# A change to a kernel

A Trainium2 kernel in raw Bass. Each change is traced through the code before it is run; then its result is given, and at the end why.

## The inputs

From the reference program:

~~~python
kernel_name = 'mk_gnn_ffn_d1_gnn_r8_95a2b8'
~~~

The reference program's inputs, by name, type and shape:

~~~text
x: float32 [12500, 256]
src: int32 [200000]
dst: int32 [200000]
edge_weight: float32 [200000]
L0_gnn_eps: float32 [1]
L0_gnn_W1: float32 [256, 256]
L0_gnn_b1: float32 [256]
L0_gnn_g1: float32 [256]
L0_gnn_be1: float32 [256]
L0_gnn_W2: float32 [256, 256]
L0_gnn_b2: float32 [256]
L0_gnn_g2: float32 [256]
L0_gnn_be2: float32 [256]
L0_ffn_W1: float32 [256, 1024]
L0_ffn_b1: float32 [1024]
L0_ffn_Wg: float32 [1024, 8]
L0_ffn_bg: float32 [8]
L0_ffn_Wd: float32 [8, 1024, 256]
L0_ffn_bd: float32 [8, 256]
~~~

## The kernel

This version passes the check below. Parts that the changes do not touch are left out, as marked.

~~~python
from contextlib import ExitStack
import concourse.bass as bass
from concourse import mybir
F32 = mybir.dt.float32
BF16 = mybir.dt.bfloat16
I32 = mybir.dt.int32
ALU = mybir.AluOpType
ACT = mybir.ActivationFunctionType
AX = mybir.AxisListType
P = 128
N = 12500
E = 200000
D = 256
DH = D // P
HID = 1024
KC = HID // P
NE = 8
EPS = 1e-5
CH = 4
CN = CH * P
NCH = -(-N // CN)
NPAD = NCH * CN
LAST = NCH - 1
# ... lines 24 to 32 left out
EGROUPS = ECOLS // G
PAIRS = -(-ETILES // (2 * G))
GROUPS = 2 * PAIRS
FULL_BLOCKS = E // (P * P)
REST = E - FULL_BLOCKS * P * P
REST_ROWS = REST // P
REST_LAST = REST % P
BN_COLS = 500
BN_N = N // BN_COLS
CAP = -(-(N + 2 * (P - 1)) // 8) * 8
PAIRS_E = NE // 2
NOWHERE = PAIRS_E * CAP
# ... lines 45 to 55 stand in the diff
    def __init__(self, eng, sem):
        self.eng, self.sem, self.n = eng, sem, 0
    def restart(self):
        self.eng.sem_clear(self.sem)
        self.n = 0
    def link(self, ins):
# ... lines 62 to 67 stand in the diff
    def sb(self, name, shape, dt=F32):
        return self.ctx.enter_context(self.nc.sbuf_tensor(f"{self.phase}_{name}", shape, dt))
    def ps(self, name, shape, dt=F32):
        return self.ctx.enter_context(self.nc.psum_tensor(f"{self.phase}_{name}", shape, dt))
    def sem(self, name):
        return self.ctx.enter_context(self.nc.semaphore(f"{self.phase}_{name}"))
def prepare(nc, c, x, src, dst, weight, gnn_eps, table, accs, halves, edge_cols, bases, flag):
    with ExitStack() as ctx:
        m = Memory(nc, ctx, "prep")
        xt = m.sb("xt", [P, 2, CH, D])
        xn = m.sb("xn", [P, 2, CH, D])
        own = m.sb("own", [P, 2, CH, D])
        stats = m.sb("stats", [P, CH, 6])
        mv = m.sb("mv", [P, 2, CH, 2])
        var = m.sb("var", [P, CH, 1])
        std = m.sb("std", [P, 2, CH, 1])
        rstd = m.sb("rstd", [P, CH, 1])
# ... lines 85 to 101 left out
        rev = m.sb("rev", [P, NE], I32)
        turned = m.ps("turned", [P, 2048])
        turned2 = m.ps("turned2", [P, 2048])
        x_in = [m.sem(f"x_in{s}") for s in range(2)]
# ... lines 106 to 110 left out
        consts = m.sem("consts")
        iotas = m.sem("iotas")
        var_ready = m.sem("var_ready")
        std_ready = m.sem("std_ready")
# ... lines 115 to 126 left out
        steps_sem = m.sem("steps")
        def chunk(t, i):
            return t[ds(i * CN, CN), :].rearrange("(j p) f -> p j f", p=P)
        def blocks(a):
            return a[0:FULL_BLOCKS * P * P].rearrange("(b q e) -> q b e", q=P, e=P)
        with nc.Block() as block:
            @block.sync
            def _(sp):
# ... lines 135 to 143 left out
                def load(i, s):
                    sp.dma_start(xt[:, s, :, :], chunk(x, i)).then_inc(x_in[s], 16)
# ... lines 146 to 152 left out
                full = (N - LAST * CN) // P
                part = (N - LAST * CN) % P
                sp.dma_start(xt[:, 0, 0:full, :],
                             x[LAST * CN:LAST * CN + full * P, :].rearrange("(j p) f -> p j f", p=P)).then_inc(x_in[0], 16)
                sp.dma_start(xt[0:part, 0, full, :], x[N - part:N, :]).then_inc(x_in[0], 16)
                sp.wait_ge(zero_set, 1)
                for t in accs[1:]:
                    sp.dma_start(t.rearrange("(p r) f -> p (r f)", p=P).rearrange("p (z w) -> p z w", z=ZRUNS),
                                 zeros[:].unsqueeze(1).to_broadcast([P, ZRUNS, ROWS * D // P // ZRUNS])).then_inc(zero_out, 16)
                for t in (table, accs[0]):
                    sp.dma_start(t[NPAD:ROWS, :], zeros[:, 0:D]).then_inc(zero_out, 16)
                sp.wait_ge(half_ready, 2)
                for h, half in enumerate((nhi, nlo)):
                    sp.dma_start(halves[h:h + 1, :].rearrange("o (b q e) -> (o q) b e", q=P, e=P),
                                 half[:, :, :]).then_inc(half_out, 16)
# ... lines 168 to 170 left out
            def _(pool):
# ... lines 172 to 178 left out
                pool.iota(rev[:], [[-1, NE]], base=NE, channel_multiplier=0).then_inc(iotas, 1)
            @block.scalar
            def _(act):
                act.wait_ge(consts, 1)
                def turn(i, s, before):
                    act.wait_ge(var_ready, i + 1)
                    act.activation(std[:, s], var[:], ACT.Sqrt).then_inc(std_ready, 1)
                    act.wait_ge(xn_ready, i + 1)
                    act.dma_start(chunk(table, i), xn[:, s]).then_inc(xn_out[s], 16)
                    if not isinstance(i, int) or i >= 2:
                        act.wait_ge(own_out[s], 16 * before)
                    act.activation(own[:, s], xn[:, s], ACT.Identity, scale=eps1[:, 0:1]).then_inc(own_ready, 1)
                    act.wait_ge(own_ready, i + 1)
                    act.dma_start(chunk(accs[0], i), own[:, s]).then_inc(own_out[s], 16)
# ... lines 193 to 198 left out
                for s in range(2):
                    act.wait_ge(xn_out[s], 16 * (LAST // 2 + 1 - s))
                    act.wait_ge(own_out[s], 16 * (LAST // 2 + 1 - s))
            @block.vector
            def _(dve):
# ... lines 204 to 215 left out
                dve.tensor_scalar(eps1[:], eps_in[:], 1.0, None, ALU.add).then_inc(consts, 1)
                dve.memset(c.joins[0:2, :], 1.0).then_inc(steps_sem, 1)
                dve.wait_ge(steps_sem, 1)
                dve.memset(c.joins[0:1, :], float(P)).then_inc(steps_sem, 1)
# ... lines 220 to 224 left out
                dve.sem_inc(half_ready, 1)
                steps.link(dve.tensor_scalar(nhalf[:], nsrc[:], P - 1, None, ALU.bitwise_and))
                steps.link(dve.tensor_copy(nlo[:], nhalf[:]))
                dve.sem_inc(half_ready, 1)
                dve.tensor_copy(nf[:], nsrc[:]).then_inc(flat_ready, 1)
                dve.tensor_copy(ng[:], ndst[:]).then_inc(flat_ready, 1)
                def turn(i, s, before):
                    steps.restart()
                    dve.wait_ge(x_in[s], 16 * (before + 1) if not isinstance(i, int) or i < LAST else 16 * (before + 2))
# ... lines 234 to 239 left out
                    dve.tensor_scalar(var[:], mv[:, s, :, 1:2], EPS, None, ALU.add).then_inc(var_ready, 1)
                    dve.wait_ge(std_ready, i + 1)
                    steps.link(dve.reciprocal(rstd[:], std[:, s]))
                    if not isinstance(i, int) or i >= 2:
                        dve.wait_ge(xn_out[s], 16 * before)
# ... lines 245 to 254 left out
                dve.wait_ge(xn_ready, LAST)
                dve.memset(xt[:, 0], 0.0).then_inc(slot_set, 1)
# ... lines 257 to 262 left out
                dve.sem_inc(turned_free, 1)
# ... lines 264 to 267 left out
                first = turned2[:, 0:EGROUPS]
# ... lines 269 to 282 left out
                dve.tensor_reduce(bad1[:], bad[:].rearrange("p g t -> p (g t)"), AX.X, ALU.add).then_inc(bad_ready, 1)
# ... lines 284 to 287 left out
            def _(pe):
                def turn(to, a):
# ... lines 290 to 303 left out
def add_edges(nc, c, table, accs, halves, edge_cols, bases, flag):
    with ExitStack() as ctx:
# ... lines 306 to 334 left out
        pool_turn = m.sem("pool_turn")
        act_turn = m.sem("act_turn")
        sp_turn = m.sem("sp_turn")
        steps_sem = m.sem("steps")
        QUADS = G // 2
        PER = G // STREAMS
        def later(i, by):
            return not isinstance(i, int) or i >= by
# ... lines 343 to 348 left out
        with nc.Block() as block:
            @block.sync
            def _(sp):
# ... lines 352 to 372 left out
            def _(pool):
                general = pool.value_load(flag[0:1, 0:1], min_val=0, max_val=1)
                def gather(i, s):
# ... lines 376 to 379 left out
                    for t in range(G):
                        pool.indirect_dma_start(
                            out=gathered[:, s, t, :], out_offset=None, in_=table[:, :],
                            in_offset=bass.IndirectOffsetOnAxis(ap=node[:, s, t:t + 1], axis=0),
                        ).then_inc(gather_in, 16)
                def group(i, s, fast):
                    if not fast:
                        gather(i, s)
                    for t in range(G):
# ... lines 389 to 395 left out
                        pool.indirect_dma_start(
                            out=accs[t % STREAMS][:, :],
                            out_offset=bass.IndirectOffsetOnAxis(ap=target[:, s, t:t + 1], axis=0),
# ... lines 399 to 407 left out
            def _(dve):
# ... lines 409 to 445 left out
            def _(pe):
# ... lines 447 to 499 left out
            def _(act):
# ... lines 501 to 506 left out
                def group_sums(i, s):
                    for q in range(QUADS):
# ... lines 509 to 512 left out
                        act.activation(sums[:, s, 2 * q:2 * q + 2, :], ps_sums[:, q, :, :], ACT.Copy).then_inc(sums_ready, 1)
# ... lines 514 to 526 left out
        self.ident = m.sb("ident", [P, P])
        self.before = m.sb("before", [P, P])
        self.after = m.sb("after", [P, P], BF16)
# ... lines 530 to 532 left out
        self.rev = m.sb("rev", [P, NE])
        self.ones = m.sb("ones", [P, P])
        self.ones16 = m.sb("ones16", [P, P], BF16)
        self.joins = m.sb("joins", [2, P], BF16)
def linear(nc, c, accs, w1, b1, g1, be1, w2, b2, g2, be2, hid, scale, shift):
    with ExitStack() as ctx:
# ... lines 539 to 541 left out
        w_sb = m.sb("w_sb", [P, 2, DH, D])
        vec = m.sb("vec", [P, 2, 3, DH])
        stats = m.sb("stats", [P, DH, BN_N, 6])
        mv = m.sb("mv", [P, DH, 2])
        std = m.sb("std", [P, DH])
# ... lines 547 to 549 left out
        ps_t = m.ps("ps_t", [P, 2, DH, CN])
        ps_h = m.ps("ps_h", [P, 2, DH, CN])
        params_in = m.sem("params_in")
# ... lines 553 to 559 left out
        var_ready = m.sem("var_ready")
        std_ready = m.sem("std_ready")
        norm_ready = m.sem("norm_ready")
        act_turn = m.sem("act_turn")
        dve_turn = m.sem("dve_turn")
        sp_turn = m.sem("sp_turn")
        steps_sem = m.sem("steps")
        def columns(i):
            return hid[:, :, ds(i * CN, CN)]
        def all_chunks(eng, chunk):
            chunk(0, 0, 0)
            chunk(1, 1, 0)
            with eng.Fori(1, LAST // 2, 1) as i:
                chunk(2 * i, 0, i)
                chunk(2 * i + 1, 1, i)
            chunk(LAST, 0, LAST // 2)
        def second(i):
            return not isinstance(i, int) or i >= 2
        with nc.Block() as block:
            @block.sync
            def _(sp):
                for a, (w, vs) in enumerate(((w1, (b1, g1, be1)), (w2, (b2, g2, be2)))):
                    sp.dma_start(w_sb[:, a, :, :], w.rearrange("(k p) o -> p k o", p=P)).then_inc(params_in, 16)
                    for b, v in enumerate(vs):
                        for h in range(DH):
                            sp.dma_start(vec[:, a, b, h:h + 1], v[h * P:(h + 1) * P].rearrange("(p o) -> p o", o=1)).then_inc(params_in, 16)
                def chunk(i, s, before):
                    if second(i):
                        sp.wait_ge(turned, i - 1)
                        sp.sem_inc(sp_turn, 1)
                    for k in range(STREAMS):
                        sp.dma_start(parts[:, s, k, :, :],
                                     accs[k][ds(i * CN, CN), :].rearrange("(j p) f -> p j f", p=P)).then_inc(parts_in[s], 16)
                all_chunks(sp, chunk)
            @block.gpsimd
            def _(pool):
                def chunk(i, s, before):
                    pool.wait_ge(parts_in[s], 16 * STREAMS * (before + 1))
                    pool.tensor_tensor(parts[:, s, 2], parts[:, s, 2], parts[:, s, 3], ALU.add).then_inc(half_sum, 1)
                all_chunks(pool, chunk)
            @block.vector
            def _(dve):
                steps = Steps(dve, steps_sem)
                def records(i, base):
                    dve.wait_ge(hid_ready, DH * (base + i + 1))
                    dve.sem_inc(dve_turn, 1)
# ... lines 606 to 608 left out
                def chunk1(i, s, before):
                    steps.restart()
                    dve.wait_ge(parts_in[s], 16 * STREAMS * (before + 1))
# ... lines 612 to 617 left out
                def affine(a, sc, sh, base):
# ... lines 619 to 623 left out
                    dve.tensor_scalar(tmp[:], mv[:, :, 1], EPS, None, ALU.add).then_inc(var_ready, 1)
                    dve.wait_ge(std_ready, a + 1)
# ... lines 626 to 629 left out
                    dve.sem_inc(norm_ready, 1)
                dve.wait_ge(params_in, 16 * 2 * (1 + 3 * DH))
                all_chunks(dve, chunk1)
                affine(0, sc1, sh1, 0)
                dve.wait_ge(hid_ready, DH * NCH)
# ... lines 635 to 638 left out
            def _(pe):
                pe.wait_ge(params_in, 16 * 2 * (1 + 3 * DH))
                def turn(i, s):
# ... lines 642 to 673 left out
            def _(act):
                act.wait_ge(params_in, 16 * 2 * (1 + 3 * DH))
                def keep_turned(i, s):
# ... lines 677 to 679 left out
                    act.activation(hT[:, s], ps_t[:, s], ACT.Copy).then_inc(hT_ready, 1)
                def keep_hidden(i, s, a, base):
                    for o in range(DH):
                        act.wait_ge(hid_done, DH * (base + i) + o + 1)
                        act.sem_inc(act_turn, 1)
                        act.activation(hid[:, o, ds(i * CN, CN)], ps_h[:, s, o, :], ACT.Identity,
                                       bias=vec[:, a, 0, o:o + 1]).then_inc(hid_ready, 1)
                def norm(i, s):
                    act.wait_ge(hid_done, DH * (NCH + i - 1))
                    act.sem_inc(act_turn, 1)
# ... lines 690 to 704 left out
                act.wait_ge(var_ready, 1)
                act.activation(std[:], tmp[:], ACT.Sqrt).then_inc(std_ready, 1)
                act.wait_ge(norm_ready, 1)
                norm(0, 1)
                with act.Fori(0, LAST // 2, 1) as i:
                    norm(2 * i + 1, 0)
                    keep_hidden(2 * i, 1, 1, NCH)
                    norm(2 * i + 2, 1)
                    keep_hidden(2 * i + 1, 0, 1, NCH)
                keep_hidden(LAST, 1, 1, NCH)
                act.wait_ge(var_ready, 2)
                act.activation(std[:], tmp[:], ACT.Sqrt).then_inc(std_ready, 1)
def gate(nc, c, x, w1, b1, wg, bg, hid, scale, shift, regions, ends):
    with ExitStack() as ctx:
        m = Memory(nc, ctx, "gate")
        w_sb = m.sb("w_sb", [P, DH, HID])
        wg_sb = m.sb("wg_sb", [P, KC, NE])
        b_sb = m.sb("b_sb", [P, KC])
# ... lines 723 to 741 stand in the diff
        token = m.sb("token", [P, CH])
        token_i = m.sb("token_i", [P, CH], I32)
        real = m.sb("real", [P, CH])
        stray = m.sb("stray", [P, CH])
        first = m.sb("first", [P, NE])
        first_i = m.sb("first_i", [P, NE], I32)
        sign_i = m.sb("sign_i", [P, NE], I32)
# ... lines 749 to 768 stand in the diff
        h_done = m.sem("h_done")
        h_ready = m.sem("h_ready")
# ... lines 771 to 926 stand in the diff
                    for j in range(CH):
# ... lines 928 to 976 stand in the diff
        b_sb = m.sb("b_sb", [P, NE, D])
        none = m.sb("none", [P, PAY])
        tile_i = m.sb("tile_i", [P, TTILES], I32)
        tile_f = m.sb("tile_f", [P, TTILES])
        past = m.sb("past", [P, TTILES])
        row = m.sb("row", [P, TTILES])
        expert = m.sb("expert", [P, TTILES])
        row_i = m.sb("row_i", [P, TTILES], I32)
        expert_i = m.sb("expert_i", [P, TTILES], I32)
        first = m.sb("first", [P, NE], I32)
        ntiles = m.sb("ntiles", [P, NE], I32)
        ntiles_f = m.sb("ntiles_f", [P, NE])
        cum = m.sb("cum", [P, NE])
# ... lines 990 to 996 stand in the diff
        ps_t = m.ps("ps_t", [P, 2, KC, P])
        ps_y = m.ps("ps_y", [P, 2, 512])
        w_in = m.sem("w_in")
        iotas = m.sem("iotas")
# ... lines 1001 to 1009 stand in the diff
        pool_turn = m.sem("pool_turn")
# ... lines 1011 to 1018 stand in the diff
                tile(u, u, 0)
            with eng.Fori(1, FULL, 1) as i:
                for u in range(U):
                    tile(U * i + u, u, i)
            for u in range(TTILES - U * FULL):
                tile(U * FULL + u, u, FULL)
        def later(i, by):
            return not isinstance(i, int) or i >= by
        with nc.Block() as block:
            @block.sync
            def _(sp):
                sp.wait_ge(none_set, 1)
                for e in range(NE):
                    end = sp.value_load(ends[0:1, e:e + 1], min_val=0, max_val=NOWHERE - P)
                    sp.dma_start(regions[ds(end, P), :], none[:]).then_inc(none_out, 16)
                sp.dma_start(regions[NOWHERE:NOWHERE + P, :], none[:]).then_inc(none_out, 16)
                sp.dma_start(b_sb[:].rearrange("p e f -> p (e f)"), bd.rearrange("e f -> (e f)").partition_broadcast(P)).then_inc(w_in, 16)
                for e in range(NE):
                    sp.dma_start(w_sb[:, e, :, :], wd[e].rearrange("(k p) o -> p k o", p=P)).then_inc(w_in, 16)
# ... lines 1038 to 1048 stand in the diff
                pool.iota(tile_i[:], [[1, TTILES]], base=0, channel_multiplier=0).then_inc(iotas, 1)
                pool.iota(first[:], [[CAP, PAIRS_E], [CAP - P, 2]], base=0, channel_multiplier=0).then_inc(iotas, 1)
                pool.iota(sign_i[:], [[0, PAIRS_E], [-2, 2]], base=1, channel_multiplier=0).then_inc(iotas, 1)
                def tile(i, u, turn):
                    pool.wait_ge(res_ready, i + 1)
                    pool.sem_inc(pool_turn, 1)
                    pool.indirect_dma_start(
                        out=out[:, :], out_offset=bass.IndirectOffsetOnAxis(ap=token[:, u % 2, :], axis=0),
                        in_=res[:, u % 2, :], in_offset=None, bounds_check=N - 1, oob_is_err=False,
                    ).then_inc(out_done[u % 2], 16)
                all_tiles(pool, tile)
                pool.wait_ge(out_done[0], 16 * ((TTILES + 1) // 2))
                pool.wait_ge(out_done[1], 16 * (TTILES // 2))
            @block.scalar
            def _(act):
                def tile(i, u, turn):
                    s = u % 2
                    act.wait_ge(turned, i + 1)
# ... lines 1067 to 1072 stand in the diff
                steps = Steps(dve, steps_sem)
                steps.link(dve.memset(none[:], 0.0))
                dve.memset(none[:, PAY_TOKEN:PAY_TOKEN + 1], float(NO_TOKEN)).then_inc(none_set, 1)
                dve.wait_ge(iotas, 3)
                steps.link(dve.tensor_copy(sign[:], sign_i[:]))
                steps.link(dve.tensor_copy(tile_f[:], tile_i[:]))
                steps.link(dve.tensor_tensor(cum[:], ends[:], first[:], ALU.subtract))
                steps.link(dve.tensor_tensor(cum[:], cum[:], sign[:], ALU.mult))
                steps.link(dve.tensor_scalar(cum[:], cum[:], float(P - 1), None, ALU.add))
                steps.link(dve.tensor_copy(ntiles[:], cum[:]))
                steps.link(dve.tensor_scalar(ntiles[:], ntiles[:], 7, None, ALU.arith_shift_right))
# ... lines 1084 to 1094 left out
                for e in range(NE):
# ... lines 1096 to 1098 left out
                    steps.link(dve.tensor_tensor(row[:], row[:], past[:], ALU.add))
                steps.link(dve.tensor_copy(row_i[:], row[:]))
                steps.link(dve.tensor_scalar(expert_i[:], expert[:], float(NE - 1), None, ALU.min))
                dve.sem_inc(table_ready, 1)
                dve.wait_ge(w_in, 16 * (NE + 1))
                dve.sem_inc(dve_turn, 1)
                def tile(i, u, turn):
                    s = u % 2
                    steps.restart()
                    e = dve.value_load(expert_i[0:1, ds(i, 1)], min_val=0, max_val=NE - 1)
                    dve.wait_ge(y_done, i + 1)
                    if later(i, 2):
# ... lines 1111 to 1119 stand in the diff
                pe.wait_ge(table_ready, 1)
# ... lines 1121 to 1131 stand in the diff
                    pe.wait_ge(hT_ready, i + 1)
                    if later(i, 2):
                        pe.wait_ge(res_ready, i - 1)
                    for k in range(KC):
                        ins = pe.matmul(ps_y[:, s, 0:D], hT[:, s, k, :], w_sb[:, ds(e, 1), k, :].rearrange("p o f -> p (o f)"),
                                        start=(k == 0), stop=(k == KC - 1))
                    ins.then_inc(y_done, 1)
                turn_tile(0, 0, 0)
                for u in range(1, U):
                    turn_tile(u, u, 0)
# ... lines 1142 to 1150 left out
def gnn_ffn(nc, x, src, dst, edge_weight, gnn_eps, gnn_w1, gnn_b1, gnn_g1, gnn_be1, gnn_w2, gnn_b2, gnn_g2, gnn_be2,
# ... lines 1152 to 1155 left out
    regions = nc.dram_tensor("regions", [REGION_ROWS, PAY], F32).ap()
# ... lines 1157 to 1190 left out
~~~

## The check

Each version is built for the chip and then run in the instruction-level simulator with its race detector on. The run must end, and the outputs must be finite and agree with the reference within bounds. A version can fail by a data race, a semaphore race, a deadlock, NaN or inf, wrong values, a read of memory that it has not written, or a refusal by the build. The simulator fills memory that was never written with NaN and refuses most reads of bytes that still belong to an earlier tile.

## Change 1, to the kernel above

~~~diff
--- before.py
+++ after.py
@@ -45,11 +45,14 @@
 STRAY = NOWHERE + P
 REGION_ROWS = STRAY + CN
 PAY_X = HID
-PAY_PROB = HID + D
-PAY_TOKEN = PAY_PROB + 1
-PAY = PAY_PROB + 4
+PAY_GATE = HID + D
+PAY_TOKEN = PAY_GATE + NE
+PAY = PAY_TOKEN + 4
 NO_TOKEN = 1 << 20
 TTILES = N // P + NE
+COUNT_AT = 2
+PLACE_AT = 3
+XN_AT = 6
 def ds(start, size):
     return bass.ds(start, size)
 class Steps:
@@ -62,6 +65,15 @@
         self.n += 1
         ins.then_inc(self.sem, 1)
         self.eng.wait_ge(self.sem, self.n)
+ROOT_GUESS = float(0x5F3759DF)
+def inverse_root(dve, steps, v, root, work, variance):
+    steps.link(dve.tensor_scalar(v, variance, EPS, None, ALU.add))
+    steps.link(dve.tensor_scalar(root.bitcast(I32), v.bitcast(I32), 1, None, ALU.arith_shift_right))
+    steps.link(dve.tensor_scalar(root.bitcast(I32), root.bitcast(I32), -1.0, ROOT_GUESS, ALU.mult, ALU.add))
+    for _ in range(3):
+        steps.link(dve.scalar_tensor_tensor(work, root, -0.5, root, ALU.mult, ALU.mult))
+        steps.link(dve.tensor_tensor(work, work, v, ALU.mult))
+        steps.link(dve.scalar_tensor_tensor(root, work, 1.5, root, ALU.add, ALU.mult))
 class Memory:
     def __init__(self, nc, ctx, phase):
         self.nc, self.ctx, self.phase = nc, ctx, phase
@@ -723,19 +735,18 @@
         bg_sb = m.sb("bg_sb", [P, NE])
         out2 = m.sb("out2", [P, DH, CN])
         xt = m.sb("xt", [P, CH, D])
+        x2 = m.sb("x2", [P, 2, CH, D])
         xn = m.sb("xn", [P, CH, D])
-        xnT = m.sb("xnT", [P, DH, CN])
+        xnT = m.sb("xnT", [P, 2, DH, CN])
         act_h = m.sb("act_h", [P, KC, CN])
-        pay = m.sb("pay", [P, CH, PAY])
+        pay = m.sb("pay", [P, 2, CH, PAY])
         stats = m.sb("stats", [P, CH, 6])
         mv = m.sb("mv", [P, CH, 2])
+        rstd = m.sb("rstd", [P, CH, 1])
         var = m.sb("var", [P, CH, 1])
-        std = m.sb("std", [P, CH, 1])
-        rstd = m.sb("rstd", [P, CH, 1])
+        half = m.sb("half", [P, CH])
         logit = m.sb("logit", [P, CH, NE])
         best = m.sb("best", [P, CH])
-        expd = m.sb("expd", [P, CH, NE])
-        total = m.sb("total", [P, CH])
         key = m.sb("key", [P, CH, NE])
         chosen = m.sb("chosen", [P, CH, NE])
         chosen16 = m.sb("chosen16", [P, CH, NE], BF16)
@@ -749,20 +760,20 @@
         sign = m.sb("sign", [P, NE])
         place = m.sb("place", [P, CH, NE])
         where = m.sb("where", [P, CH])
-        where_i = m.sb("where_i", [P, CH], I32)
+        where_i = m.sb("where_i", [P, 2, CH], I32)
         ps_x = m.ps("ps_x", [P, CH, D])
         ps_h = m.ps("ps_h", [P, 2, CN])
         ps_b = m.ps("ps_b", [P, 2, CH, P])
-        ps_g = m.ps("ps_g", [P, CH, NE])
-        ps_p = m.ps("ps_p", [P, CH + 1, NE])
+        ps_g = m.ps("ps_g", [P, 512])
+        ps_p = m.ps("ps_p", [P, 512])
+        ps_gate = ps_g[:, 0:CH * NE].rearrange("p (j e) -> p j e", e=NE)
+        ps_place = ps_p[:, 0:(CH + 1) * NE].rearrange("p (j e) -> p j e", e=NE)
         params_in = m.sem("params_in")
         iotas = m.sem("iotas")
-        consts = m.sem("consts")
         x_in = m.sem("x_in")
         out2_ready = m.sem("out2_ready")
         turned_back = m.sem("turned_back")
-        var_ready = m.sem("var_ready")
-        std_ready = m.sem("std_ready")
+        moments_ready = m.sem("moments_ready")
         xn_ready = m.sem("xn_ready")
         xn_turned = m.sem("xn_turned")
         xnT_ready = m.sem("xnT_ready")
@@ -771,156 +782,191 @@
         back_done = m.sem("back_done")
         back_ready = m.sem("back_ready")
         logit_done = m.sem("logit_done")
-        logit_ready = m.sem("logit_ready")
-        exp_ready = m.sem("exp_ready")
         chosen_ready = m.sem("chosen_ready")
         place_done = m.sem("place_done")
-        pay_ready = m.sem("pay_ready")
-        sent = m.sem("sent")
+        where_ready = m.sem("where_ready")
+        x2_copied = m.sem("x2_copied")
+        sent = [m.sem(f"sent{s}") for s in range(2)]
         act_turn = m.sem("act_turn")
         pool_turn = m.sem("pool_turn")
         steps_sem = m.sem("steps")
         PARAMS = 3 + KC
         def all_chunks(eng, chunk):
-            chunk(0)
-            with eng.Fori(1, LAST, 1) as i:
-                chunk(i)
-            chunk(LAST)
-        def later(i):
-            return not isinstance(i, int) or i >= 1
+            chunk(0, 0, 0)
+            chunk(1, 1, 0)
+            with eng.Fori(1, LAST // 2, 1) as i:
+                chunk(2 * i, 0, i)
+                chunk(2 * i + 1, 1, i)
+            chunk(LAST, 0, LAST // 2)
+        def later(i, by=1):
+            return not isinstance(i, int) or i >= by
+        def is_last(i):
+            return isinstance(i, int) and i == LAST
         with nc.Block() as block:
             @block.sync
             def _(sp):
+                def load(i):
+                    if later(i):
+                        sp.wait_ge(moments_ready, i)
+                    sp.dma_start(xt[:, 0, :], x[ds(i * CN, P), :]).then_inc(x_in, 16)
+                    if is_last(i):
+                        part = N - LAST * CN - P
+                        sp.dma_start(xt[0:part, 1, :], x[N - part:N, :]).then_inc(x_in, 16)
+                    else:
+                        sp.dma_start(xt[:, 1:CH, :], x[ds(i * CN + P, CN - P), :].rearrange("(j p) f -> p j f", p=P)).then_inc(x_in, 16)
+                load(0)
                 sp.dma_start(w_sb[:], w1.rearrange("(k p) o -> p k o", p=P)).then_inc(params_in, 16)
                 sp.dma_start(wg_sb[:], wg.rearrange("(k p) o -> p k o", p=P)).then_inc(params_in, 16)
                 sp.dma_start(bg_sb[:], bg.partition_broadcast(P)).then_inc(params_in, 16)
                 for k in range(KC):
                     sp.dma_start(b_sb[:, k:k + 1], b1[k * P:(k + 1) * P].rearrange("(p o) -> p o", o=1)).then_inc(params_in, 16)
-                def chunk(i):
-                    if later(i):
-                        sp.wait_ge(var_ready, i)
-                    if isinstance(i, int) and i == LAST:
-                        full, part = divmod(N - LAST * CN, P)
-                        sp.dma_start(xt[:, 0:full, :],
-                                     x[LAST * CN:LAST * CN + full * P, :].rearrange("(j p) f -> p j f", p=P)).then_inc(x_in, 16)
-                        sp.dma_start(xt[0:part, full, :], x[N - part:N, :]).then_inc(x_in, 16)
-                    else:
-                        sp.dma_start(xt[:], x[ds(i * CN, CN), :].rearrange("(j p) f -> p j f", p=P)).then_inc(x_in, 16)
-                all_chunks(sp, chunk)
+                load(1)
+                with sp.Fori(2, LAST, 1) as i:
+                    load(i)
+                load(LAST)
             @block.gpsimd
             def _(pool):
                 pool.iota(token_i[:], [[P, CH]], base=0, channel_multiplier=1).then_inc(iotas, 1)
                 pool.iota(first_i[:], [[CAP, PAIRS_E], [CAP - 1, 2]], base=0, channel_multiplier=0).then_inc(iotas, 1)
                 pool.iota(sign_i[:], [[0, PAIRS_E], [-2, 2]], base=1, channel_multiplier=0).then_inc(iotas, 1)
-                def chunk(i):
-                    pool.wait_ge(pay_ready, i + 1)
-                    pool.wait_ge(back_ready, KC * (i + 1))
+                def send(i, s):
+                    pool.wait_ge(where_ready, i + 1)
+                    pool.wait_ge(x2_copied, i + 1)
                     pool.sem_inc(pool_turn, 1)
                     for j in range(CH):
                         pool.indirect_dma_start(
                             out=regions[:, :],
-                            out_offset=bass.IndirectOffsetOnAxis(ap=where_i[:, j:j + 1], axis=0),
-                            in_=pay[:, j, :], in_offset=None,
-                        ).then_inc(sent, 16)
+                            out_offset=bass.IndirectOffsetOnAxis(ap=where_i[:, s, j:j + 1], axis=0),
+                            in_=pay[:, s, j, :], in_offset=None,
+                        ).then_inc(sent[s], 16)
+                def chunk(i, s, before):
+                    if later(i):
+                        send(i - 1, 1 - s)
+                    if later(i, 2):
+                        pool.wait_ge(sent[s], 16 * CH * before)
+                    pool.wait_ge(moments_ready, i + 1)
+                    pool.sem_inc(pool_turn, 1)
+                    pool.tensor_copy(pay[:, s, :, PAY_X:PAY_X + D], x2[:, s]).then_inc(x2_copied, 1)
                 all_chunks(pool, chunk)
-                pool.wait_ge(sent, 16 * CH * NCH)
+                send(LAST, 0)
+                for s in range(2):
+                    pool.wait_ge(sent[s], 16 * CH * (LAST // 2 + 1 - s))
             @block.scalar
             def _(act):
                 act.wait_ge(params_in, 16 * PARAMS)
-                act.wait_ge(consts, 1)
-                def chunk(i):
+                def second_output(i):
                     if later(i):
                         act.wait_ge(turned_back, i)
-                    act.sem_inc(act_turn, 1)
+                        act.sem_inc(act_turn, 1)
                     for k in range(DH):
                         ins = act.activation(out2[:, k, :], hid[:, k, ds(i * CN, CN)], ACT.Relu,
                                              scale=scale[:, k:k + 1], bias=shift[:, k:k + 1])
                     ins.then_inc(out2_ready, 1)
-                    act.wait_ge(var_ready, i + 1)
-                    act.activation(std[:], var[:], ACT.Sqrt).then_inc(std_ready, 1)
+                def keep_xnT(i, s):
                     act.wait_ge(xn_turned, i + 1)
-                    act.activation(xnT[:], ps_x[:].rearrange("p c f -> p (c f)").rearrange("p (k n) -> p k n", k=DH), ACT.Copy).then_inc(xnT_ready, 1)
+                    act.activation(xnT[:, s], ps_x[:].rearrange("p c f -> p (c f)").rearrange("p (k n) -> p k n", k=DH),
+                                   ACT.Copy).then_inc(xnT_ready, 1)
+                def chunk(i, s, before):
+                    if not is_last(i):
+                        second_output(i + 1)
                     for k in range(KC):
                         act.wait_ge(h_done, KC * i + k + 1)
-                        if k == 0 and later(i):
-                            act.wait_ge(logit_done, i)
-                            act.wait_ge(back_done, KC * i)
                         act.activation(act_h[:, k, :], ps_h[:, k % 2, :], ACT.Gelu, bias=b_sb[:, k:k + 1]).then_inc(h_ready, 1)
-                    act.wait_ge(logit_ready, i + 1)
-                    act.activation(expd[:], logit[:], ACT.Exp).then_inc(exp_ready, 1)
+                        if k == XN_AT and not is_last(i):
+                            keep_xnT(i + 1, 1 - s)
+                second_output(0)
+                keep_xnT(0, 0)
                 all_chunks(act, chunk)
             @block.vector
             def _(dve):
                 steps = Steps(dve, steps_sem)
-                dve.memset(pay[:, :, PAY_TOKEN:PAY], 0.0)
+                dve.memset(pay[:, :, :, PAY_TOKEN:PAY], 0.0)
                 dve.wait_ge(iotas, 3)
                 steps.link(dve.tensor_copy(sign[:], sign_i[:]))
                 steps.link(dve.tensor_copy(token[:], token_i[:]))
                 steps.link(dve.tensor_scalar(stray[:], token[:], float(STRAY), None, ALU.add))
                 steps.link(dve.tensor_copy(first[:], first_i[:]))
-                dve.wait_ge(params_in, 16 * PARAMS)
-                dve.sem_inc(consts, 1)
-                def chunk(i):
-                    steps.restart()
-                    if isinstance(i, int) and i == LAST:
-                        dve.wait_ge(x_in, 16 * (LAST + 2))
-                    else:
-                        dve.wait_ge(x_in, 16 * (i + 1))
+                wide = [P, CH, NE]
+                def residual(i, s):
+                    dve.wait_ge(x_in, 32 * (i + 1))
                     dve.wait_ge(turned_back, i + 1)
-                    if later(i):
-                        dve.wait_ge(sent, 16 * CH * i)
-                    steps.link(dve.tensor_tensor(pay[:, :, PAY_X:PAY_X + D], xt[:], ps_x[:], ALU.add))
+                    if later(i, 2):
+                        dve.wait_ge(x2_copied, i - 1)
+                    steps.link(dve.tensor_tensor(x2[:, s], xt[:], ps_x[:], ALU.add))
                     for j in range(CH):
-                        ins = dve.bn_stats(stats[:, j, :], pay[:, j, PAY_X:PAY_X + D])
+                        ins = dve.bn_stats(stats[:, j, :], x2[:, s, j, :])
                     steps.link(ins)
                     for j in range(CH):
                         ins = dve.bn_aggr(mv[:, j, :], stats[:, j, :])
                     steps.link(ins)
-                    dve.tensor_scalar(var[:], mv[:, :, 1:2], EPS, None, ALU.add).then_inc(var_ready, 1)
-                    dve.wait_ge(std_ready, i + 1)
-                    steps.link(dve.reciprocal(rstd[:], std[:]))
+                    dve.sem_inc(moments_ready, 1)
+                    inverse_root(dve, steps, var[:, :, 0], rstd[:, :, 0], half[:], mv[:, :, 1])
+                def normalise(i, s):
+                    if later(i):
+                        dve.wait_ge(xn_turned, i)
                     for j in range(CH):
-                        ins = dve.tensor_scalar(xn[:, j, :], pay[:, j, PAY_X:PAY_X + D], mv[:, j, 0:1],
+                        ins = dve.tensor_scalar(xn[:, j, :], x2[:, s, j, :], mv[:, j, 0:1],
                                                 rstd[:, j, 0:1], ALU.subtract, ALU.mult)
                     ins.then_inc(xn_ready, 1)
+                def keep_back(i, s, k, before):
+                    if k == 0 and later(i, 2):
+                        dve.wait_ge(sent[s], 16 * CH * before)
+                    dve.wait_ge(back_done, KC * i + k + 1)
+                    dve.tensor_copy(pay[:, s, :, k * P:(k + 1) * P], ps_b[:, k % 2, :, :]).then_inc(back_ready, 1)
+                def choose(i, s):
+                    gates = pay[:, s, :, PAY_GATE:PAY_GATE + NE]
+                    dve.wait_ge(logit_done, i + 1)
+                    steps.link(dve.tensor_tensor(logit[:], ps_gate, bg_sb[:].unsqueeze(1).to_broadcast(wide), ALU.add))
+                    steps.link(dve.tensor_reduce(best[:], logit[:], AX.X, ALU.max))
+                    steps.link(dve.tensor_tensor(gates, logit[:], best[:].unsqueeze(2).to_broadcast(wide), ALU.subtract))
+                    dve.tensor_copy(pay[:, s, :, PAY_TOKEN], token[:])
+                    steps.link(dve.scalar_tensor_tensor(key[:], gates, 0.0, c.rev[:].unsqueeze(1).to_broadcast(wide),
+                                                        ALU.is_ge, ALU.mult))
+                    steps.link(dve.tensor_reduce(best[:], key[:], AX.X, ALU.max))
+                    steps.link(dve.tensor_tensor(chosen[:], key[:], best[:].unsqueeze(2).to_broadcast(wide), ALU.is_equal))
+                    if is_last(i):
+                        steps.link(dve.tensor_scalar(real[:], token[:], float(N), None, ALU.is_lt))
+                        steps.link(dve.tensor_tensor(chosen[:], chosen[:], real[:].unsqueeze(2).to_broadcast(wide), ALU.mult))
+                    dve.tensor_tensor(chosen16[:], chosen[:], sign[:].unsqueeze(1).to_broadcast(wide), ALU.mult).then_inc(chosen_ready, 1)
+                    steps.link(dve.tensor_scalar(token[:], token[:], float(CN), None, ALU.add))
+                def find_places(i, s):
+                    dve.wait_ge(place_done, i + 1)
+                    steps.link(dve.tensor_tensor(place[:], ps_place[:, 0:CH, :], first[:].unsqueeze(1).to_broadcast(wide), ALU.add))
+                    steps.link(dve.tensor_tensor(place[:], place[:], chosen[:], ALU.mult))
+                    if is_last(i):
+                        steps.link(dve.tensor_reduce(where[:], place[:], AX.X, ALU.add))
+                        steps.link(dve.tensor_scalar(real[:], real[:], -1.0, 1.0, ALU.mult, ALU.add))
+                        steps.link(dve.tensor_tensor(real[:], real[:], stray[:], ALU.mult))
+                        steps.link(dve.tensor_tensor(where_i[:, s, :], where[:], real[:], ALU.add))
+                    else:
+                        steps.link(dve.tensor_reduce(where[:], place[:], AX.X, ALU.add))
+                        steps.link(dve.tensor_copy(where_i[:, s, :], where[:]))
+                    steps.link(dve.tensor_tensor(first[:], first[:], ps_place[:, CH, :], ALU.add))
+                    dve.sem_inc(where_ready, 1)
+                def chunk(i, s, before):
+                    steps.restart()
+                    if not is_last(i):
+                        residual(i + 1, 1 - s)
                     for k in range(KC):
-                        dve.wait_ge(back_done, KC * i + k + 1)
-                        dve.tensor_copy(pay[:, :, k * P:(k + 1) * P], ps_b[:, k % 2, :, :]).then_inc(back_ready, 1)
-                    dve.wait_ge(logit_done, i + 1)
-                    wide = [P, CH, NE]
-                    steps.link(dve.tensor_tensor(logit[:], ps_g[:], bg_sb[:].unsqueeze(1).to_broadcast(wide), ALU.add))
-                    steps.link(dve.tensor_reduce(best[:], logit[:], AX.X, ALU.max))
-                    steps.link(dve.tensor_tensor(logit[:], logit[:], best[:].unsqueeze(2).to_broadcast(wide), ALU.subtract))
-                    dve.sem_inc(logit_ready, 1)
-                    steps.link(dve.tensor_scalar(key[:], logit[:], 0.0, None, ALU.is_ge))
-                    steps.link(dve.tensor_tensor(key[:], key[:], c.rev[:].unsqueeze(1).to_broadcast(wide), ALU.mult))
-                    steps.link(dve.tensor_reduce(best[:], key[:], AX.X, ALU.max))
-                    dve.tensor_tensor(chosen[:], key[:], best[:].unsqueeze(2).to_broadcast(wide), ALU.is_equal)
-                    steps.link(dve.tensor_scalar(real[:], token[:], float(N), None, ALU.is_lt))
-                    steps.link(dve.tensor_tensor(chosen[:], chosen[:], real[:].unsqueeze(2).to_broadcast(wide), ALU.mult))
-                    dve.tensor_tensor(chosen16[:], chosen[:], sign[:].unsqueeze(1).to_broadcast(wide), ALU.mult).then_inc(chosen_ready, 1)
-                    dve.wait_ge(exp_ready, i + 1)
-                    steps.link(dve.tensor_reduce(total[:], expd[:], AX.X, ALU.add))
-                    dve.reciprocal(pay[:, :, PAY_PROB], total[:])
-                    dve.tensor_copy(pay[:, :, PAY_TOKEN], token[:])
-                    dve.wait_ge(place_done, i + 1)
-                    steps.link(dve.tensor_tensor(place[:], ps_p[:, 0:CH, :], first[:].unsqueeze(1).to_broadcast(wide), ALU.add))
-                    steps.link(dve.tensor_tensor(place[:], place[:], chosen[:], ALU.mult))
-                    steps.link(dve.tensor_reduce(where[:], place[:], AX.X, ALU.add))
-                    steps.link(dve.tensor_scalar(real[:], real[:], -1.0, 1.0, ALU.mult, ALU.add))
-                    steps.link(dve.tensor_tensor(real[:], real[:], stray[:], ALU.mult))
-                    steps.link(dve.tensor_tensor(where_i[:], where[:], real[:], ALU.add))
-                    dve.sem_inc(pay_ready, 1)
-                    dve.tensor_tensor(first[:], first[:], ps_p[:, CH, :], ALU.add)
-                    steps.link(dve.tensor_scalar(token[:], token[:], float(CN), None, ALU.add))
+                        keep_back(i, s, k, before)
+                        if k == 1 and not is_last(i):
+                            normalise(i + 1, 1 - s)
+                        if k == PLACE_AT and later(i):
+                            find_places(i - 1, 1 - s)
+                    choose(i, s)
+                steps.restart()
+                residual(0, 0)
+                normalise(0, 0)
+                dve.wait_ge(params_in, 16 * PARAMS)
                 all_chunks(dve, chunk)
+                find_places(LAST, 0)
                 steps.restart()
                 steps.link(dve.tensor_scalar(sign[:], sign[:], 0.5 * (P - 1), -0.5 * (P - 1), ALU.mult, ALU.add))
                 steps.link(dve.tensor_tensor(ends[:], first[:], sign[:], ALU.add))
             @block.tensor
             def _(pe):
                 pe.wait_ge(params_in, 16 * PARAMS)
-                def chunk(i):
+                def turn_back(i):
                     pe.wait_ge(out2_ready, i + 1)
                     if later(i):
                         pe.wait_ge(xnT_ready, i)
@@ -928,49 +974,63 @@
                         for k in range(DH):
                             ins = pe.transpose(ps_x[:, j, k * P:(k + 1) * P], out2[:, k, j * P:(j + 1) * P], c.ident[:])
                     ins.then_inc(turned_back, 1)
+                def turn_xn(i):
                     pe.wait_ge(xn_ready, i + 1)
                     flat = ps_x[:].rearrange("p c f -> p (c f)")
                     for k in range(DH):
                         for j in range(CH):
                             ins = pe.transpose(flat[:, k * CN + j * P:k * CN + (j + 1) * P], xn[:, j, k * P:(k + 1) * P], c.ident[:])
                     ins.then_inc(xn_turned, 1)
-                    pe.wait_ge(xnT_ready, i + 1)
-                    def back(k):
-                        pe.wait_ge(h_ready, KC * i + k + 1)
-                        if k >= 2 or later(i):
-                            pe.wait_ge(back_ready, KC * i + k - 1)
-                        for j in range(CH):
-                            ins = pe.transpose(ps_b[:, k % 2, j, :], act_h[:, k, j * P:(j + 1) * P], c.ident[:])
-                        ins.then_inc(back_done, 1)
+                def back(i, k):
+                    pe.wait_ge(h_ready, KC * i + k + 1)
+                    if k >= 2 or later(i):
+                        pe.wait_ge(back_ready, KC * i + k - 1)
+                    for j in range(CH):
+                        ins = pe.transpose(ps_b[:, k % 2, j, :], act_h[:, k, j * P:(j + 1) * P], c.ident[:])
+                    ins.then_inc(back_done, 1)
+                def count(i):
+                    pe.wait_ge(chosen_ready, i + 1)
+                    if later(i):
+                        pe.wait_ge(where_ready, i)
+                    for j in range(CH + 1):
+                        for b in range(min(j, CH)):
+                            ins = pe.matmul(ps_place[:, j, :], c.ones16[:], chosen16[:, b, :],
+                                            start=(b == 0), stop=(j == CH and b == CH - 1))
+                        if j < CH:
+                            ins = pe.matmul(ps_place[:, j, :], c.after[:], chosen16[:, j, :], start=(j == 0), stop=True)
+                    ins.then_inc(place_done, 1)
+                def chunk(i, s, before):
                     for k in range(KC):
+                        if k == 0:
+                            pe.wait_ge(xnT_ready, i + 1)
                         if k >= 2 or later(i):
                             pe.wait_ge(h_ready, KC * i + k - 1)
                         for q in range(DH):
-                            ins = pe.matmul(ps_h[:, k % 2, :], w_sb[:, q, k * P:(k + 1) * P], xnT[:, q, :],
+                            ins = pe.matmul(ps_h[:, k % 2, :], w_sb[:, q, k * P:(k + 1) * P], xnT[:, s, q, :],
                                             start=(q == 0), stop=(q == DH - 1))
                         ins.then_inc(h_done, 1)
                         if k >= 1:
-                            back(k - 1)
-                    back(KC - 1)
+                            back(i, k - 1)
+                        if k == 0 and not is_last(i):
+                            turn_back(i + 1)
+                        if k == COUNT_AT and later(i):
+                            count(i - 1)
+                        if k == XN_AT and not is_last(i):
+                            turn_xn(i + 1)
+                    back(i, KC - 1)
                     if later(i):
-                        pe.wait_ge(logit_ready, i)
+                        pe.wait_ge(chosen_ready, i)
                     for j in range(CH):
                         for k in range(KC):
-                            ins = pe.matmul(ps_g[:, j, :], act_h[:, k, j * P:(j + 1) * P], wg_sb[:, k, :],
+                            ins = pe.matmul(ps_gate[:, j, :], act_h[:, k, j * P:(j + 1) * P], wg_sb[:, k, :],
                                             start=(k == 0), stop=(k == KC - 1))
                     ins.then_inc(logit_done, 1)
-                    pe.wait_ge(chosen_ready, i + 1)
-                    if later(i):
-                        pe.wait_ge(pay_ready, i)
-                    for j in range(CH + 1):
-                        for b in range(min(j, CH)):
-                            ins = pe.matmul(ps_p[:, j, :], c.ones16[:], chosen16[:, b, :],
-                                            start=(b == 0), stop=(j == CH and b == CH - 1))
-                        if j < CH:
-                            ins = pe.matmul(ps_p[:, j, :], c.after[:], chosen16[:, j, :], start=(j == 0), stop=True)
-                    ins.then_inc(place_done, 1)
+                turn_back(0)
+                turn_xn(0)
                 all_chunks(pe, chunk)
+                count(LAST)
 def experts(nc, c, wd, bd, regions, ends, out):
+    SLOTS = 6
     with ExitStack() as ctx:
         m = Memory(nc, ctx, "exp")
         w_sb = m.sb("w_sb", [P, NE, KC, D])
@@ -990,7 +1050,10 @@
         sign_i = m.sb("sign_i", [P, NE], I32)
         sign = m.sb("sign", [P, NE])
         offset = m.sb("offset", [P, NE])
-        pay = m.sb("pay", [P, 3, PAY])
+        expd = m.sb("expd", [P, 2, NE])
+        total = m.sb("total", [P, 2, 1])
+        prob = m.sb("prob", [P, 2, 1])
+        pay = m.sb("pay", [P, SLOTS, PAY])
         hT = m.sb("hT", [P, 2, KC, P])
         res = m.sb("res", [P, 2, D])
         token = m.sb("token", [P, 2, 1], I32)
@@ -1001,9 +1064,10 @@
         none_set = m.sem("none_set")
         none_out = m.sem("none_out")
         table_ready = m.sem("table_ready")
-        pay_in = [m.sem(f"pay_in{s}") for s in range(3)]
+        pay_in = [m.sem(f"pay_in{s}") for s in range(SLOTS)]
         turned = m.sem("turned")
         hT_ready = m.sem("hT_ready")
+        total_ready = m.sem("total_ready")
         y_done = m.sem("y_done")
         res_ready = m.sem("res_ready")
         out_done = [m.sem(f"out_done{s}") for s in range(2)]
@@ -1011,8 +1075,7 @@
         dve_turn = m.sem("dve_turn")
         sp_turn = m.sem("sp_turn")
         steps_sem = m.sem("steps")
-        U = 6
-        TURNS = -(-TTILES // U)
+        U = SLOTS
         FULL = TTILES // U
         def all_tiles(eng, tile):
             for u in range(U):
@@ -1038,11 +1101,11 @@
                 sp.wait_ge(none_out, 16 * (NE + 1))
                 sp.wait_ge(table_ready, 1)
                 def tile(i, u, turn):
-                    if later(i, 3):
-                        sp.wait_ge(res_ready, i - 2)
+                    if later(i, SLOTS):
+                        sp.wait_ge(res_ready, i - SLOTS + 1)
                         sp.sem_inc(sp_turn, 1)
                     at = sp.value_load(row_i[0:1, ds(i, 1)], min_val=0, max_val=NOWHERE)
-                    sp.dma_start(pay[:, u % 3, :], regions[ds(at, P), :]).then_inc(pay_in[u % 3], 16)
+                    sp.dma_start(pay[:, u % SLOTS, :], regions[ds(at, P), :]).then_inc(pay_in[u % SLOTS], 16)
                 all_tiles(sp, tile)
             @block.gpsimd
             def _(pool):
@@ -1067,6 +1130,10 @@
                     if later(i, 2):
                         act.wait_ge(y_done, i - 1)
                     act.activation(hT[:, s], ps_t[:, s], ACT.Copy).then_inc(hT_ready, 1)
+                    if later(i, 2):
+                        act.wait_ge(res_ready, i - 1)
+                    act.activation(expd[:, s, :], pay[:, u % SLOTS, PAY_GATE:PAY_GATE + NE], ACT.Exp,
+                                   accum_out=total[:, s, :]).then_inc(total_ready, 1)
                 all_tiles(act, tile)
             @block.vector
             def _(dve):
@@ -1111,9 +1178,12 @@
                         dve.wait_ge(out_done[s], 16 * (3 * turn + u // 2))
                     dve.sem_inc(dve_turn, 1)
                     steps.link(dve.tensor_tensor(res[:, s, :], ps_y[:, s, 0:D], b_sb[:, ds(e, 1), :].rearrange("p o f -> p (o f)"), ALU.add))
-                    dve.tensor_copy(token[:, s, :], pay[:, u % 3, PAY_TOKEN:PAY_TOKEN + 1])
-                    dve.scalar_tensor_tensor(res[:, s, :], res[:, s, :], pay[:, u % 3, PAY_PROB:PAY_PROB + 1],
-                                             pay[:, u % 3, PAY_X:PAY_X + D], ALU.mult, ALU.add).then_inc(res_ready, 1)
+                    dve.tensor_copy(token[:, s, :], pay[:, u % SLOTS, PAY_TOKEN:PAY_TOKEN + 1])
+                    dve.wait_ge(total_ready, i + 1)
+                    dve.sem_inc(dve_turn, 1)
+                    steps.link(dve.reciprocal(prob[:, s, :], total[:, s, :]))
+                    dve.scalar_tensor_tensor(res[:, s, :], res[:, s, :], prob[:, s, :],
+                                             pay[:, u % SLOTS, PAY_X:PAY_X + D], ALU.mult, ALU.add).then_inc(res_ready, 1)
                 all_tiles(dve, tile)
             @block.tensor
             def _(pe):
@@ -1121,11 +1191,11 @@
                 pe.wait_ge(w_in, 16 * (NE + 1))
                 def turn_tile(i, u, turn):
                     s = u % 2
-                    pe.wait_ge(pay_in[u % 3], 16 * (2 * turn + u // 3 + 1))
+                    pe.wait_ge(pay_in[u % SLOTS], 16 * (turn + 1))
                     if later(i, 2):
                         pe.wait_ge(hT_ready, i - 1)
                     for k in range(KC):
-                        ins = pe.transpose(ps_t[:, s, k, :], pay[:, u % 3, k * P:(k + 1) * P], c.ident[:])
+                        ins = pe.transpose(ps_t[:, s, k, :], pay[:, u % SLOTS, k * P:(k + 1) * P], c.ident[:])
                     ins.then_inc(turned, 1)
                 def multiply(i, s):
                     e = pe.value_load(expert_i[0:1, ds(i, 1)], min_val=0, max_val=NE - 1)
~~~

### Trace

1. The hunks, in order.
   - Constants: PAY_GATE=1280, PAY_TOKEN=1288, PAY=1292; COUNT_AT=2, PLACE_AT=3, XN_AT=6.
   - `inverse_root`: a bit-trick root on VectorE replaces Sqrt.
   - Gate buffers: new `x2`, `half`; `xnT`, `pay`, `where_i` get two slots; `ps_g`, `ps_p` become one bank each.
   - Gate semaphores: `moments_ready`, `where_ready`, `x2_copied`, `sent[2]` are new; `consts`, `var_ready`, `std_ready`, `logit_ready`, `exp_ready`, `pay_ready` go.
   - Gate streams on SP, Pool, ACT, DVE and PE: a pipeline skewed by one chunk.
   - Experts: six `pay` slots, the Exp moved here with `accum_out`, new `total_ready`.

2. Chunk indices. N=12500 and CN=512 give NCH=25, LAST=24. `all_chunks` runs 0, 1, then Fori 1..11 gives 2..23, then 24 with before=12. The last load takes 128 rows at 12288 and part=212-128=84 rows at 12416, ending at 12500. Every load adds 32 to `x_in`, which matches `32 * (i + 1)`. `load(i)` waits `moments_ready >= i`, set only after residual(i-1) has consumed `xt` and waited 32*i, so two loads never share the count in flight. The unwritten part of `xt` in chunk 24 keeps chunk 23's finite rows.

3. `inverse_root` numerically. var = mv+EPS; the bits are shifted right by 1 as int32, then multiplied by -1.0 and 0x5F3759DF added. The arithmetic is fp32, so a number near 5e8 loses a few low bits, which only disturbs the guess. The result near 1.07e9 fits int32. Three steps `root*(1.5-0.5*v*root²)` reach about fp32 accuracy. Views are [P, CH] throughout, and each instruction is linked. The values agree with 1/sqrt.

4. Space. Gate: `pay` 2*4*1292*4=41344, `act_h` 16384, `w_sb`, `x2` and `xnT` 8192 each, `out2`, `xt`, `xn` 4096 each, with small tiles about 96 KB. If `hid` is fp32 over 12800 columns, it adds 102400; constants add a few KB. About 201 KB against about 212,800 bytes, with 11 KB or so left, though the `hid` allocation line is left out. PSUM: 2+2+2+1+1 = 8 banks, exactly the eight the Trainium skill's PSUM page gives. Experts grows by about 15.6 KB, without trouble.

5. Start-up order. PE turn_back(0) needs `out2_ready` 1 from ACT's second_output(0); DVE residual(0) needs `x_in` 32 and `turned_back` 1; normalise(0) gives `xn_ready` 1; turn_xn(0) gives `xn_turned` 1; keep_xnT(0,0) gives `xnT_ready` 1. SP issues the params before load(1), so the 11*16 params arrive without waiting for DVE. No circle.

6. Middle trip, i=10, s=0. PE k=0 needs `xnT_ready` 11, then turn_back(11) needs `out2_ready` 12; ACT's second_output(11) needs only `turned_back` 11. DVE residual(11) needs `turned_back` 12 and `x2_copied` 10. Pool's copy of chunk 9 follows send(8), which needs `where_ready` 9 from find_places(8) in DVE chunk 9. PE k=2 counts chunk 9 after `chosen_ready` 10; DVE at k=3 waits `place_done` 10. PE k=6 turn_xn(11) needs `xn_ready` 12, set after DVE's k=1; ACT waits for it after Gelu 6, and Gelu 6 needs h_done 87, issued before turn_xn. Everything advances; chunk 24 skips the lookahead and count(24), find_places(24), send(24) follow.

7. Does the removed ACT wait on `logit_done` and `back_done` expose `act_h`? Gelu k of chunk i waits `h_done >= 8*i+k+1`, incremented by a matmul issued after chunk i-1's transposes and gate matmuls. The PSUM page of the Trainium skill says MATMULs start and complete in program order, so those reads are over. The same order protects `xnT[1-s]`: `xn_turned` i+2 is later than chunk i-1's matmuls.

8. Does the removed `pool.wait_ge(back_ready, ...)` let a send see half-written `pay`? send(i) waits `where_ready >= i+1`, posted after linked instructions in find_places(i). The copies of chunk i, its gates and its token are earlier on the same strict-FIFO VectorE queue, and the linked instruction's completion comes behind them. The Pool's own x columns are covered by `x2_copied >= i+1`, an explicit wait that also joins the eight cores.

9. Slot reuse. `pay[s]` and `where_i[s]`: DVE waits `sent[s] >= 64*before` at k=0 and Pool waits the same before its copy. For chunk 10, 64*5 covers chunks 0,2,4,6,8; send(10) cannot be issued before find_places(10), so no later increment helps that wait along. `x2[s]`: residual(i) waits `x2_copied >= i-1`, covering the copy of i-2; normalise reads are on DVE itself, and the linked steps of choose that follow them come before the overwrite. The final `sent` values are 64*13 and 64*12, matching 13 and 12 sends.

10. PSUM ordering. `ps_x`: turn_back(i+1) waits `xnT_ready` i+1; turn_xn waits `xn_ready`, posted after residual's read. `ps_gate`: rewritten after `chosen_ready >= i`, which follows the linked logit read. `ps_place`: rewritten after `where_ready >= i`, which follows the linked read for `first`. Each group in those banks ends before the next `start`, so the cleared bits harm nothing.

11. Values in choose. gates = logit-best, key = (gates>=0)*rev, chosen16 carries the sign as before. Skipping `real` in chunks 0..23 is right because token stays below 12288; chunk 24 still masks and routes to `stray`. `chosen` survives until find_places(i-1), which precedes choose(i). All 1292 columns are written: 1024 h, 256 x, 8 gates, token, three zeroed by the memset over both slots.

12. Experts. TTILES=105, U=6, FULL=17, remainder 3. SP tile i waits `res_ready >= i-5`, meaning tile i-6 has finished; PE waits `16*(turn+1)` on slot u, matching one load per turn. ACT Exp follows `turned >= i+1`, so the payload has landed; `res_ready >= i-1` frees `total[s]`. DVE waits `total_ready >= i+1`, links the reciprocal, then forms res. Does the last use release `pay`? All three readers precede `res_ready`. 1/sum(exp(gates)) equals the former probability. `accum_out` delivers the row sum by the ScalarE table page of the Trainium skill. `TURNS` is deleted, and no printed remaining line uses it; lines 1142 to 1150 are left out.

13. Forecast: no fault found. The riskiest access is ACT's overwrite of `act_h` without the old waits, closed by `act.wait_ge(h_done, KC * i + k + 1)` and in-order matmul completion. Residual risk lies in space, the int32 bit trick and the unseen lines.

Verdict before the run: it passes the check (chance of passing: 84 in 100).

### Result

The version passed the check.

## Why change 1 passed

A near version read memory that it had not written, or went out of bounds:

~~~text
RuntimeError: Attempt to read data for sbuf tensor gate_x2 (id: 78) accessed memory that's potentially conflicting with
  - lin_parts (line 81, 
~~~

From that version to this one:

~~~diff
--- before.py
+++ after.py
@@ -832,4 +832,5 @@
                 def send(i, s):
                     pool.wait_ge(where_ready, i + 1)
+                    pool.wait_ge(x2_copied, i + 1)
                     pool.sem_inc(pool_turn, 1)
                     for j in range(CH):
@@ -844,5 +845,6 @@
                     if later(i, 2):
                         pool.wait_ge(sent[s], 16 * CH * before)
-                        pool.sem_inc(pool_turn, 1)
+                    pool.wait_ge(moments_ready, i + 1)
+                    pool.sem_inc(pool_turn, 1)
                     pool.tensor_copy(pay[:, s, :, PAY_X:PAY_X + D], x2[:, s]).then_inc(x2_copied, 1)
                 all_chunks(pool, chunk)
~~~

The easiest place to break is the Pool's new copy, `pool.tensor_copy(pay[:, s, :, PAY_X:PAY_X + D], x2[:, s])`. It reads `x2`, which only VectorE writes, in `residual`. The line that keeps it right is `pool.wait_ge(moments_ready, i + 1)`.

In `residual(i, s)` the add into `x2[:, s]` passes through `steps.link`, so VectorE waits for its completion. The two linked statistics steps and `dve.sem_inc(moments_ready, 1)` come later. A count of i+1 therefore means that chunk i's rows are in `x2`.

The near version had no such wait before the copy. Its other wait there, on `sent[s]`, applies only from chunk 2 and concerns the destination `pay`. Chunk 0 had nothing tying the read to its producer. From chunk 1 on, the copy stands behind `send(i - 1, 1 - s)`, whose wait on `where_ready` is met only after `residual(i)`, so the order came indirectly.

The message reports a read of `gate_x2` that potentially conflicts with `lin_parts`, a buffer of the earlier `linear` phase: the bytes had not yet become gate data. The message does not name the instruction; in the printed code the copy of chunk 0 is the only read of `x2` that the near version left unordered behind its write. The rule comes from the check, which refuses a read of bytes that still belong to an earlier tile, and from the code, where within this Block engines are ordered only by explicit waits.

The wait makes no circle: of the Pool's counts `residual(i)` itself waits only for `x2_copied >= i - 1`, which the copy of chunk i-2 supplies.

The trace in hindsight. The forecast was right. Steps 8 and 9 came nearest to the deciding place. Step 8 covered the sends behind the copy, and step 9 covered the reuse of `x2[s]` after the copy. Neither asked whether `x2[s]` is written before the copy first reads it. `moments_ready` was traced only for the `xt` loads, in step 2, so the wait on it before the copy, which the near version lacked, was never examined. Step 13 ranked `act_h` as the riskiest access instead.



Step 4 rested on the left-out `hid` allocation, and step 12 on lines 1142 to 1150; the passing build settles the fit and the removed `TURNS`. The pass also settles the int32 root guess within the check's bounds. The chip: not run.

To carry over. When a change gives an engine a new copy from a buffer that another engine fills, check that a wait on the producer's count, or on a count that comes only after it, stands before the first read, in the first trips as well; a wait that frees the destination slot does not order the source unless its count, too, comes only after the producer's.
